# A change to a kernel

A Trainium2 kernel in raw Bass for eight cores. Each change is traced through the code before it is run; then its result is given, and at the end why.

## The inputs

The reference program's inputs, by name, type and shape, before any split over the cores:

~~~text
x: float32 [32, 100, 512]
ctx_4096: float32 [32, 1444, 512]
L0_attn_attn_qkvw: float32 [512, 1536]
L0_attn_attn_qkvb: float32 [1536]
L0_attn_attn_ow: float32 [512, 512]
L0_attn_attn_ob: float32 [512]
L0_xattn_wq: float32 [512, 512]
L0_xattn_wk: float32 [128, 512]
L0_xattn_wv: float32 [128, 512]
L0_xattn_wo: float32 [512, 512]
L0_xattn_ln_w: float32 [512]
L0_ffn_gate_wq: int32 [1792, 512]
L0_ffn_gate_scale: float32 [1792]
L0_ffn_up_wq: int32 [1792, 512]
L0_ffn_up_scale: float32 [1792]
L0_ffn_down_wq: int32 [512, 1792]
L0_ffn_down_scale: float32 [512]
~~~

## The kernel

This version passes the check below. Parts that the changes do not touch are left out, as marked.

~~~python
from contextlib import ExitStack
import concourse.bass as bass
from concourse import mybir
F32 = mybir.dt.float32
F32R = mybir.dt.float32r
I32 = mybir.dt.int32
ALU = mybir.AluOpType
ACT = mybir.ActivationFunctionType
AX = mybir.AxisListType
CORES, ALL_BATCHES = 8, 32
BATCH, SEQ, HID = ALL_BATCHES // CORES, 100, 512
TOK = BATCH * SEQ
CTX = 1444
HEADS, HD = 32, 16
KV = 8
REP = HEADS // KV
FFN = 1792
EARLY = 12
P = 128
CH = HID // P
EPS = 1e-5
SCALE = 0.25
VW = HD + 1
UN = [484, 480, 480]
UNITS = len(UN)
U0 = [sum(UN[:u]) for u in range(UNITS)]
UT = 4
KTN = [UN[k // UT] // UT for k in range(UNITS * UT)]
KT = len(KTN)
K0 = [sum(KTN[:k]) for k in range(KT)]
KTW, UW = max(KTN), max(UN)
TERMS = 3
STACK = TERMS * HD
PAIRS = 2
# ... lines 35 to 50 stand in the diff
        nc.tensor.matmul(out, ah, bh, start=first and n == 0, stop=False)
        nc.tensor.matmul(out, ah, bl, start=False, stop=False)
        last = nc.tensor.matmul(out, al, bh, start=False, stop=end and n == len(lhs) - 1)
    return last
# ... lines 55 to 87 stand in the diff
        done = nc.tensor.matmul(out[0:UNITS * REST, 0:UR], rest_queries[:, at:at + UNITS * REST], keys[:, R0[unit]:R0[unit] + UR],
                                start=unit == 0, stop=unit == UNITS - 1)
    return done
# ... lines 91 to 99 left out
    def bank(self, name):
        return self.uses[name] % self.banks
# ... lines 102 to 108 left out
def encode_schedule():
# ... lines 110 to 209 left out
    maxima(TAIL[4])
    steps += [("ctx_turned", BATCH * UNITS - 1), ("normed_turned", b)]
# ... lines 212 to 218 stand in the diff
    CTX_UNITS = BATCH * UNITS
    HALF_HEADS = HEADS // 2
    QUADS = HALF_HEADS // 4
    QUAD = (0, 2, 1, 3)
# ... lines 223 to 225 left out
    with ExitStack() as ctx:
        def sb(name, shape, dt):
            return ctx.enter_context(nc.sbuf_tensor("e_" + name, shape, dt))
        def sem(name):
            return ctx.enter_context(nc.semaphore("e_" + name))
# ... lines 231 to 234 left out
        ident = sb("ident", [P, P], F32)
        zeros = sb("zeros", [1, P], F32)
# ... lines 237 to 245 left out
        otok = sb("otok", [SEQ, HID], F32)
        hn = otok
# ... lines 248 to 254 stand in the diff
        stats = sb("stats", [SEQ, 6], F32)
        mv = sb("mv", [SEQ, 2], F32)
# ... lines 257 to 268 left out
        ps_s = ctx.enter_context(nc.psum_tensor("e_ps_s", [P, 4, 512], F32))
        ps_x = ctx.enter_context(nc.psum_tensor("e_ps_x", [P, 2, 512], F32))
# ... lines 271 to 302 left out
        x_read = [sem(f"x_read{i}") for i in range(2)]
        rsum_done = sem("rsum_done")
        oT_high = sem("oT_high")
# ... lines 306 to 318 left out
        kst0_ready = sem("kst0_ready")
        qst0_ready = sem("qst0_ready")
# ... lines 321 to 327 stand in the diff
        pieces = [wqkv[:, :, HID:2 * HID], wqkv[:, :, 0:HID], wqkv[:, :, 2 * HID:3 * HID], wout, wqT]
        before = [None, None, ("keys", CH - 1), ("queries", CH - 1), ("values", BATCH - 1)]
        first_use = {("keys", 0): 0, ("queries", 0): 1, ("values", 0): 2, ("project", 0): 3, ("early_queries", 0): 4}
# ... lines 331 to 338 left out
        def in_bank(head):
            chunk, rest = divmod(head, 8)
# ... lines 341 to 343 left out
        def highs(n):
# ... lines 345 to 353 left out
        def _(sp):
# ... lines 355 to 370 left out
            for h in range(2):
                rows = slice(2 * h, 2 * h + 2)
# ... lines 373 to 390 left out
            for step, *at in schedule:
# ... lines 392 to 410 left out
                elif step == "early_keys":
# ... lines 412 to 414 left out
                    load_key_stacks(nc.sync, kst0, kparts[0], 0, kst0_in)
                elif step == "early_queries" and at[0] == CH - 1:
                    for m in range(CH):
                        wait_read(sp, ("early_queries", m))
                    for part, q in enumerate((q0_h, q0_l)):
# ... lines 420 to 431 stand in the diff
            for i in range(2):
                sp.wait_ge(x1_sent[i], 16 * (BATCH // 2))
                sp.wait_ge(kp_sent[i], 2 * 16 * (CTX_UNITS // 2))
        @block.tensor
        def _(pe):
            def use(step):
                i = ring.bank(step)
                if ring.before(step) > 0:
                    pe.wait_ge(x_read[i], ring.before(step))
                return ps_x[:, i, :], x_full[i]
# ... lines 442 to 445 left out
            def features(step, slot, tokens=slice(0, TOK), chunks=range(CH)):
                out, full = use(step)
# ... lines 448 to 452 left out
            def hidden(step, left, slot):
                out, full = use(step)
                triple(nc, out[0:SEQ, :], left, [(w_h[:, slot, c, :], w_l[:, slot, c, :]) for c in range(CH)]).then_inc(full, 1)
            def turn_rows(step, src):
                out, full = use(step)
                for c in range(CH):
                    done = nc.tensor.transpose(out[:, c * SEQ:(c + 1) * SEQ], src[:, c * P:(c + 1) * P], ident[0:SEQ, 0:SEQ])
                done.then_inc(full, 1)
            def scores(b, n):
# ... lines 462 to 467 left out
                for two in range(2):
                    for m in range(2):
                        for r in range(2 * two, 2 * two + 2):
                            rows = slice(32 * r, 32 * r + 32)
                            done = nc.tensor.matmul(ps_s[0:SEQ, r, m * 2 * SEQ:(m + 1) * 2 * SEQ], qT[rows, 2 * n + m, batch(b)],
                                                    kdiag[rows, 2 * n + m, :, batch(b)], start=True, stop=True)
                    done.then_inc(s_full, 1)
            def turn(step):
# ... lines 476 to 478 left out
                out, full = use(step)
                for c in range(4):
                    done = nc.tensor.transpose(out[0:SEQ, c * SEQ:(c + 1) * SEQ], prob[:, n, in_bank(4 * QUAD[j] + c), :], ident[0:SEQ, 0:SEQ])
                done.then_inc(full, 1)
            def weigh(b, n, j):
# ... lines 484 to 487 left out
                for c in range(4):
                    done = nc.tensor.matmul(ps_o[32 * c:32 * c + VW, j, :], vself[:, b, HALF_HEADS * n + 4 * QUAD[j] + c, :],
# ... lines 490 to 515 left out
            def turn_values(step):
# ... lines 517 to 519 left out
                out, full = use(step)
                for t in range(UT):
                    done = nc.tensor.transpose(out[0:w, t * P:(t + 1) * P], vT[:, t * w:(t + 1) * w], ident[:, :])
# ... lines 523 to 526 left out
            for s in schedule:
# ... lines 528 to 560 left out
                elif step == "max":
                    if at[0] == 0:
                        pe.wait_ge(kst0_in, 16 * KST_DMAS)
                        pe.wait_ge(qst0_in, 16 * QST_DMAS)
                    _, pair, tile, unit = maximum(at[0])
# ... lines 566 to 574 stand in the diff
                    ctx_keys(*at)
                elif step == "ctx_values":
# ... lines 577 to 580 left out
        def _(act):
            def weights(piece, *half):
                slot = piece % 2
# ... lines 584 to 595 left out
            for s in schedule:
# ... lines 597 to 599 left out
                elif step == "inputs":
                    rows = slice(2 * at[0], 2 * at[0] + 2)
# ... lines 602 to 666 left out
        def _(dve):
# ... lines 668 to 705 left out
            for s in schedule:
# ... lines 707 to 771 left out
                elif step == "normed_turned":
                    dve.wait_ge(hT_high, at[0] + 1)
                    nc.vector.tensor_tensor(xT_l[:, :, batch(at[0])], tokens4(ps_x[:, ring.bank(s), :]),
                                            xT_h[:, :, batch(at[0])].bitcast(F32), ALU.subtract).then_inc(x_read[ring.bank(s)], 1)
                elif step == "early_queries":
                    m = at[0]
                    dve.wait_ge(q0_high, m + 1)
                    nc.vector.scalar_tensor_tensor(q0_l[:, m, :], ps_x[:, ring.bank(s), 0:SEQ], SCALE, q0_h[:, m, :].bitcast(F32),
                                                   ALU.mult, ALU.subtract).then_inc(x_read[ring.bank(s)], 1)
                elif step == "max":
                    n = at[0]
                    _, pair, tile, unit = maximum(n)
# ... lines 784 to 809 stand in the diff
            identity(nc, pool, ident[:, :], zeroed).then_inc(const_done, 1)
            nc.gpsimd.memset(vself[:, :, :, HD:VW], 1.0).then_inc(const_done, 1)
            nc.gpsimd.memset(vaug[:, :, :, :, HD:VW], 1.0).then_inc(const_done, 1)
# ... lines 813 to 815 left out
            for step, *at in schedule:
                if step == "split":
                    n = at[0]
                    u, c = divmod(n, CH)
# ... lines 820 to 831 left out
                elif step == "ctx_read":
                    u = at[0]
                    w = UN[u % UNITS]
# ... lines 835 to 837 left out
                    nc.gpsimd.tensor_tensor(kp_l[:, u % 2, 0:w], kp_l[:, u % 2, 0:w], kp_h[:, u % 2, 0:w].bitcast(F32),
                                            ALU.subtract).then_inc(kp_low, 1)
                elif step == "early_keys":
                    pool.wait_ge(w_split, 2 * len(pieces) + 1)
                    nc.gpsimd.memset(kst0[:, :, :].bitcast(F32), 1.0).then_inc(kst0_ready, 1)
# ... lines 843 to 849 stand in the diff
                    nc.gpsimd.memset(kst1[:, :, :].bitcast(F32), 1.0).then_inc(kst1_ones, 1)
                elif step == "scores" and at[1] == 1:
# ... lines 852 to 854 left out
                    nc.gpsimd.tensor_tensor(xb[:, b % 2, :], xb[:, b % 2, :], bout_b[:, :], ALU.add).then_inc(xb_done, 1)
# ... lines 856 to 867 left out
class FeedMemory:
    STAGES = 4
    HOLD = 4
    def __init__(self, nc, ctx):
        def sb(name, shape, dt):
            return ctx.enter_context(nc.sbuf_tensor("f_" + name, shape, dt))
# ... lines 874 to 891 left out
def feed_forward(nc, y, down_h, raw, lows, x2, x2T_h, x2T_l, gate_h, up_h, low_flag, gate_in, gscale, up_in, uscale, down_in, dscale, y_out):
    def build(m, ctx, minus_half, eps):
        def sb(name, shape, dt):
            return ctx.enter_context(nc.sbuf_tensor("f_" + name, shape, dt))
        def sem(name):
            return ctx.enter_context(nc.semaphore("f_" + name))
        TILES = FFN // P
        PIECES = 3
        STAGES = m.STAGES
        HOLD = m.HOLD
# ... lines 902 to 905 left out
        UNITS = [(tile, 0, BATCH - 1) for tile in range(PRE)] + [(tile, BATCH - 1, BATCH) for tile in range(PRE)]
# ... lines 907 to 1188 left out
def attend(nc, vaug, kst0, kst1, qst0, qrest0, kst1_in, kst1_ones, first_mrow_in, xT_h, xT_l, wq_h, wq_l, qparts, kparts, x1_in, wo, gate_in, up_in, down_in, size_scratch, x2, x2T_h, x2T_l, gate_h, up_h, low_flag, feed):
    with ExitStack() as ctx:
        def sb(name, shape, dt):
            return ctx.enter_context(nc.sbuf_tensor("c_" + name, shape, dt))
        def sem(name):
            return ctx.enter_context(nc.semaphore("c_" + name))
        HH = GROUPS * REP
        SLOTS = 3
        STEPS = PARTS * KT
        LEAD = 5
        AHEAD = 8
        QB = 2
        TILES = FFN // P
        PIECES = [("wo", c, None) for c in range(CH)] + [(kind, tile, src) for tile in range(TILES) for kind, src in
# ... lines 1203 to 1213 left out
        MX = 3
        with ExitStack() as before:
# ... lines 1216 to 1231 stand in the diff
        oT_h = sb("oT_h", [P, CH, SEQ], F32R)
        oT_l = sb("oT_l", [P, CH, SEQ], F32R)
# ... lines 1234 to 1245 left out
        size_col = sb("size_col", [P, 1], F32)
        size_row = sb("size_row", [1, P], F32)
# ... lines 1248 to 1254 stand in the diff
        zeroed = sem("zeroed")
        const_done = sem("const_done")
        q_zeroed = [sem(f"q_zeroed{b}") for b in range(QB)]
        k_ones = [None, kst1_ones] + [sem(f"k_ones{i}") for i in range(2, SLOTS)]
        kst_in = [sem("kst_in0"), kst1_in] + [sem(f"kst_in{i}") for i in range(2, SLOTS)]
        f_full = sem("f_full")
        q_high = sem("q_high")
        q_sent = sem("q_sent")
        qst_in = [sem(f"qst_in{b}") for b in range(QB)]
        mx_full = sem("mx_full")
# ... lines 1265 to 1271 stand in the diff
        mrow_in = sem("mrow_in")
        st_full = [sem(f"st_full{i}") for i in range(PAIRS)]
# ... lines 1274 to 1278 left out
        oT_full = sem("oT_full")
        oT_high = sem("oT_high")
        proj_full = sem("proj_full")
# ... lines 1282 to 1287 left out
        x2T_full = sem("x2T_full")
        x2T_high = sem("x2T_high")
# ... lines 1290 to 1299 left out
        def taken_by(s):
            if s < KT - LEAD:
                return MAXIMA + AHEAD + max(0, -(-(s + 1) * (MAXIMA - AHEAD) // (KT - LEAD)))
            return min(PARTS * MAXIMA, MAXIMA + -(-(s + 1 + LEAD) * MAXIMA // KT))
        def taken(s):
            return range(taken_by(s - 1), taken_by(s))
        def maxima_of(s):
            return next((h for h in range(1, PARTS) if taken_by(s - 2) < MAXIMA * (h + 1) <= taken_by(s - 1)), None)
# ... lines 1308 to 1314 stand in the diff
                parts[2] = [("out", h - 1)] + parts[2]
            if h % HALVES == 0 and h > 0 and k in AFTER:
                parts[2] = [(AFTER[k], h // HALVES - 1)] + parts[2]
            if s in (LOW_AT, FLAG_AT):
                parts[2] = parts[2] + [("low" if s == LOW_AT else "flag", 0)]
            return parts
        AFTER = {2: "o_turned", 4: "proj", 6: "norm", 7: "x2_turned"}
        NO_BANK = ("norm", "low", "flag")
        last = [("out", PARTS - 1)] + [(kind, BATCH - 1) for kind in AFTER.values()]
        first = []
# ... lines 1325 to 1329 left out
        def bank_of(use):
            return LAST_BANK if use in last else place[use] % MX
        def loads(n, slots):
            return n // slots + (n % slots > 0)
        def load_piece(queue, i):
            kind, at, src = PIECES[i]
            if kind == "wo":
                queue.dma_start(stage[:, i % STAGES, :].bitcast(F32), wo[:, at, :]).then_inc(piece_in[i % STAGES], 16)
            else:
                queue.dma_start(stage[:, i % STAGES, :], src[at]).then_inc(piece_in[i % STAGES], 16)
        block = ctx.enter_context(nc.Block())
        @block.sync
        def _(sp):
            def load_keys(h):
                b, part = divmod(h, HALVES)
# ... lines 1345 to 1356 stand in the diff
                load_query_stacks(nc.sync, qst[b % QB], qrest[b % QB], qparts, b, qst_in[b % QB])
            def load_maxima(h):
# ... lines 1359 to 1365 stand in the diff
                sp.dma_start(x1[:, :], x1_in[b]).then_inc(x1_in_sb, 16)
            def load_pieces(pieces):
# ... lines 1368 to 1371 left out
            def send_queries(m):
                sp.wait_ge(mx_read, place["features", m] + 1)
                for part, q in enumerate((q_h, q_l)):
                    sp.dma_start(qparts[part, 1:, m].rearrange("b p t -> p b t"),
# ... lines 1376 to 1404 left out
        def _(pe):
            def to_bank(use):
# ... lines 1407 to 1409 left out
                elif i >= MX:
                    pe.wait_ge(mx_read, i - MX + 1)
                return bank_of(use)
            def take_maximum(n):
                h, pair, tile, unit = maximum(n)
                b, part = divmod(h, HALVES)
                if n % MAXIMA == 0:
                    if b > 0:
                        pe.wait_ge(qst_in[b % QB], 16 * QST_DMAS * loads(b, QB))
                    pe.wait_ge(kst_in[h % SLOTS], 16 * KST_DMAS * loads(h, SLOTS))
# ... lines 1420 to 1428 stand in the diff
                at = slice(m * P, (m + 1) * P)
# ... lines 1430 to 1438 stand in the diff
                h, k = divmod(s, KT)
                if k == 0 and pair == 0:
                    if h == 0:
                        pe.wait_ge(first_mrow_in, 16 * MROW_DMAS)
                    else:
                        pe.wait_ge(mrow_in, 16 * MROW_DMAS * h)
# ... lines 1445 to 1453 stand in the diff
                b, part = divmod(h, HALVES)
                if k == 0 and h > 0:
                    pe.wait_ge(pv_read, h)
                for pair in range(PAIRS):
                    pe.wait_ge(exp_done[pair], s + 1)
                for c in range(GROUPS):
                    done = nc.tensor.matmul(ps_pv[32 * c:32 * c + VW, 0:REP * SEQ], vaug[0:KTN[k], b, k, GROUPS * part + c, :],
                                            prob[0:KTN[k], s % 2, c, :], start=k == 0, stop=k == KT - 1)
                done.then_inc(pv_done, 1)
            def turn_outputs(h):
                pe.wait_ge(pv_read, h + 1)
                bank = to_bank(("out", h))
                for i in range(REP):
                    done = nc.tensor.transpose(ps_mx[0:SEQ, bank, i * P:(i + 1) * P], oT[:, i * SEQ:(i + 1) * SEQ], ident[:, :])
                done.then_inc(o_full, 1)
            def turn_rows(step, src, full):
                bank = to_bank(step)
                for c in range(CH):
                    done = nc.tensor.transpose(ps_mx[:, bank, c * SEQ:(c + 1) * SEQ], src[:, c * P:(c + 1) * P], ident[0:SEQ, 0:SEQ])
# ... lines 1473 to 1476 left out
            def project(b):
# ... lines 1478 to 1481 left out
                triple(nc, ps_mx[0:SEQ, bank, :], [(oT_h[:, c, :], oT_l[:, c, :]) for c in range(CH)],
                       [(wo_h[:, c, :], wo_l[:, c, :]) for c in range(CH)]).then_inc(proj_full, 1)
            def turn_normed(b):
                pe.wait_ge(x2_done, b + 1)
                turn_rows(("x2_turned", b), x2[:, b, :], x2T_full)
            def nothing(at):
                pass
# ... lines 1489 to 1495 stand in the diff
                parts = step_work(s) if s < STEPS else [[]] * 4
                if s < STEPS:
                    scores(s, 0)
                for kind, at in parts[0] + parts[1]:
                    fill[kind](at)
                if s < STEPS:
                    scores(s, 1)
                for kind, at in parts[2]:
# ... lines 1504 to 1511 left out
            def x2_split():
                pe.wait_ge(mx_read, place["x2_turned", BATCH - 1] + 1)
# ... lines 1514 to 1518 left out
        def _(act):
            def read_output(h):
                act.wait_ge(pv_done, KT * (h + 1))
# ... lines 1522 to 1527 stand in the diff
                    act.wait_ge(st_full[pair], s + 1)
                    if s >= 2:
                        act.wait_ge(pv_done, s - 1)
                    nc.scalar.activation(prob[0:KTN[k], s % 2, 2 * pair:2 * pair + 2, :], ps_st[0:KTN[k], pair, :, 0:REP * SEQ],
# ... lines 1532 to 1537 stand in the diff
                        act.wait_ge(piece_kept, kept(i))
                        load_piece(nc.scalar, i + STAGES)
# ... lines 1540 to 1548 left out
        def _(dve):
            def take_maximum(n):
                h, pair, tile, unit = maximum(n)
                bank = bank_of(("max", n))
                dve.wait_ge(mx_full, n - MAXIMA + 1)
# ... lines 1554 to 1560 stand in the diff
                if n % MAXIMA == MAXIMA - 1:
# ... lines 1562 to 1569 stand in the diff
                nc.vector.tensor_scalar(q_h[:, m, SEQ:TOK], scores, SCALE, None, ALU.mult).then_inc(q_high, 1)
                dve.wait_ge(q_high, m + 1)
                nc.vector.scalar_tensor_tensor(q_l[:, m, SEQ:TOK], scores, SCALE, q_h[:, m, SEQ:TOK].bitcast(F32),
# ... lines 1573 to 1591 stand in the diff
                if h > 0:
                    dve.wait_ge(mx_read, place["out", h - 1] + 1)
                nc.vector.reciprocal(rsum[:, :].rearrange("p (i c) -> p i c", i=REP), o[:, :, :, HD]).then_inc(rsum_done, 1)
                dve.wait_ge(rsum_done, h + 1)
                b, part = divmod(h, HALVES)
                if b > 0:
                    dve.wait_ge(oT_full, b)
                nc.vector.tensor_tensor(otok[:, part].rearrange("p (c i d) -> p i c d", c=GROUPS, i=REP), o[:, :, :, 0:HD],
                                        rsum[:, :].rearrange("p (i c) -> p i c", i=REP).unsqueeze(3).to_broadcast([SEQ, REP, GROUPS, HD]),
                                        ALU.mult).then_inc(mx_read, 1)
# ... lines 1602 to 1609 stand in the diff
                if b > 0:
                    dve.wait_ge(proj_full, b)
                split_turned(("o_turned", b), oT_full, oT_high, oT_h[:, :, :], oT_l[:, :, :])
            def split_normed(b):
                tokens = slice(b * SEQ, (b + 1) * SEQ)
                if b == 0:
                    dve.wait_ge(q_sent, 2 * 16 * CH)
                split_turned(("x2_turned", b), x2T_full, x2T_high, x2T_h[:, :, tokens], x2T_l[:, :, tokens])
            def residual(b):
                dve.wait_ge(proj_full, b + 1)
# ... lines 1620 to 1648 left out
        def _(pool):
            identity(nc, pool, ident[:, :], zeroed).then_inc(const_done, 1)
            nc.gpsimd.memset(minus_half[:, :], -0.5).then_inc(const_done, 1)
# ... lines 1652 to 1662 stand in the diff
                if kind != "wo":
                    if at == 0:
                        pool.wait_ge(f_full, CH)
                    high = gate_h if kind == "gate" else up_h
                    nc.gpsimd.tensor_copy(high[:, at, :], stage[:, i % STAGES, :]).then_inc(piece_kept, 1)
# ... lines 1668 to 1671 left out
                nc.gpsimd.tensor_tensor(wo_l[:, at, :], piece, wo_h[:, at, :].bitcast(F32), ALU.subtract).then_inc(piece_kept, 1)
# ... lines 1673 to 1690 left out
def program(nc, x, xT, ctxT, wqkv, bqk, bv, wout, bout, wqT, lnw, wkvT, head_mask, wo, gate, gscale, up, uscale, down, dscale, y):
    def scratch(name, shape, dt):
        return nc.dram_tensor(name, shape, dt, kind="Internal").ap()
    x1 = scratch("x1_scratch", (BATCH, SEQ, HID), F32)
    qparts = scratch("qparts_scratch", (2, BATCH, CH, P, SEQ), F32)
    kparts = scratch("kparts_scratch", (BATCH, 2, P, CTX), F32)
    low = scratch("low_scratch", (P, 1), F32)
    with ExitStack() as ctx:
        def sb(name, shape, dt):
            return ctx.enter_context(nc.sbuf_tensor(name, shape, dt))
# ... lines 1701 to 1703 left out
        vaug = sb("vaug", [KTW, BATCH, KT, KV, VW], F32)
        with ExitStack() as before:
            def early(name, shape):
                return before.enter_context(nc.sbuf_tensor(name, shape, F32))
            y_sb = early("y_sb", [SEQ, BATCH, HID])
            down_h = before.enter_context(nc.sbuf_tensor("f_down_h", [P, FFN // P, HID], F32R))
        with ExitStack() as before:
            stage = early("e_stage", [P, 3, 2 * HID])
            xT_f = early("e_xT_f", [P, CH, TOK])
            bv_b = early("e_bv_b", [SEQ, HID])
            bqk_b = early("e_bqk_b", [P, 2 * CH])
# ... lines 1715 to 1728 stand in the diff
        with ExitStack() as before:
            xT_h = before.enter_context(nc.sbuf_tensor("e_xT_h", [P, CH, TOK], F32R))
            xT_l = before.enter_context(nc.sbuf_tensor("e_xT_l", [P, CH, TOK], F32R))
            w_h = before.enter_context(nc.sbuf_tensor("e_w_h", [P, 2, CH, HID], F32R))
            w_l = before.enter_context(nc.sbuf_tensor("e_w_l", [P, 2, CH, HID], F32R))
            xb = early("e_xb", [SEQ, 2, HID])
        gate_h = sb("gate_h", [P, EARLY, HID], F32R)
        up_h = sb("up_h", [P, EARLY, HID], F32R)
# ... lines 1737 to 1743 stand in the diff
        x2T_l = sb("x2T_l", [P, CH, TOK], F32R)
        low_flag = sb("low_flag", [1, 1], I32)
        attend(nc, vaug, kst0, kst1, qst0, qrest0, kst1_in, kst1_ones, mrow_in, xT_h, xT_l, w_h[:, 0], w_l[:, 0], qparts, kparts, x1, wo,
               gate, up, down, low, x2, x2T_h, x2T_l, gate_h, up_h, low_flag,
               feed_forward(nc, y_sb, down_h, raw, lows, x2, x2T_h, x2T_l, gate_h, up_h, low_flag, gate, gscale, up, uscale, down, dscale, y))
# ... lines 1749 to 1783 left out
        for core in range(CORES):
# ... lines 1785 to 1790 left out
~~~

## The check

Each version is built for the chip and then run in the instruction-level simulator with its race detector on. The run must end, and the outputs must be finite and agree with the reference within bounds. A version can fail by a data race, a semaphore race, a deadlock, NaN or inf, wrong values, a read of memory that it has not written, or a refusal by the build. The simulator fills memory that was never written with NaN and refuses most reads of bytes that still belong to an earlier tile.

## Change 1, to the kernel above

~~~diff
--- before.py
+++ after.py
@@ -35,16 +35,18 @@
 HALVES = KV // (2 * PAIRS)
 GROUPS = 2 * PAIRS
 PARTS = BATCH * HALVES
-COLS = 2 * REP * SEQ
-FULL, REST = divmod(COLS, P)
-PER_PAIR = FULL * UNITS + 1
-MAXIMA = PAIRS * PER_PAIR
+ROW = 64
+COLS = REP * SEQ
+GROUP_FULL, GROUP_REST = divmod(COLS, P)
+FULL, REST = 2 * GROUP_FULL, 2 * GROUP_REST
+PER_PAIR = FULL * UNITS
+MAXIMA = PAIRS * (PER_PAIR + 1)
 UR = CTX // UNITS + 1
 R0 = [0, UR, CTX - UR]
 REST_COLS = (2 * UNITS - 1) * REST
-MROW_DMAS = 2 * (PAIRS + 1)
+MROW_DMAS = 2 * 2 * 2
 KST_DMAS = 2 * TERMS
-QST_DMAS = 2 * TERMS + TERMS
+QST_DMAS = 2 * 2 * TERMS
 def triple(nc, out, lhs, rhs, first=True, end=True):
     last = None
     for n, ((ah, al), (bh, bl)) in enumerate(zip(lhs, rhs)):
@@ -55,33 +57,43 @@
 def load_key_stacks(queue, keys, kparts, part, loaded):
     for group in range(2):
         for r, kind in enumerate((0, 0, 1)):
-            at = STACK * group + HD * r
+            at = ROW * group + HD * r
             src = kparts[kind].rearrange("(h a g d) k -> h g d a k", h=HALVES, a=PAIRS, g=2)
             queue.dma_start(keys[at:at + HD].bitcast(F32), src[part, group]).then_inc(loaded, 16)
 def load_query_stacks(queue, queries, rest_queries, qparts, b, loaded):
     for group in range(2):
         for r, kind in enumerate((0, 1, 0)):
-            at = STACK * group + HD * r
+            at = ROW * group + HD * r
             src = qparts[kind, b].rearrange("a (g d i) t -> g d a (i t)", g=2, i=REP)[group]
-            cols = slice(group * REP * SEQ, (group + 1) * REP * SEQ)
-            queue.dma_start(queries[at:at + HD, :, cols].bitcast(F32), src).then_inc(loaded, 16)
-            if group == 1:
-                rest = rest_queries[at:at + HD, :, (UNITS - 1) * REST:UNITS * REST].bitcast(F32)
-                queue.dma_start(rest, src[:, :, REP * SEQ - REST:REP * SEQ]).then_inc(loaded, 16)
-def load_maxima_rows(queue, queries, part, high, low, loaded):
-    for r, (rows, rest) in enumerate((high, low)):
-        to = queries[2 * STACK + r:2 * STACK + r + 1, part * PAIRS:(part + 1) * PAIRS, :].bitcast(F32)
+            queue.dma_start(queries[at:at + HD, :, :].bitcast(F32), src).then_inc(loaded, 16)
+            first = (UNITS - 1) * REST + group * GROUP_REST
+            rest = rest_queries[at:at + HD, :, first:first + GROUP_REST].bitcast(F32)
+            queue.dma_start(rest, src[:, :, GROUP_FULL * P:COLS]).then_inc(loaded, 16)
+def load_maxima_rows(queue, queries, part, rows, rest, loaded):
+    for group in range(2):
+        at = ROW * group + STACK
+        to = queries[at:at + 2, part * PAIRS:(part + 1) * PAIRS, :].bitcast(F32)
         for a in range(PAIRS):
-            queue.dma_start(to[:, a, 0:FULL * P], rows[a * FULL:(a + 1) * FULL, :].bitcast(F32)).then_inc(loaded, 16)
-        queue.dma_start(to[:, :, FULL * P:COLS], rest[:, :].bitcast(F32)).then_inc(loaded, 16)
+            first = (group * PAIRS + a) * 2 * GROUP_FULL
+            queue.dma_start(to[:, a, 0:GROUP_FULL * P], rows[first:first + 2 * GROUP_FULL, :].bitcast(F32)).then_inc(loaded, 16)
+            queue.dma_start(to[:, a, GROUP_FULL * P:COLS], rest[a:a + 1, :, group * GROUP_REST:(group + 1) * GROUP_REST].bitcast(F32)
+                            ).then_inc(loaded, 16)
+def column(pair, tile):
+    group, tile = divmod(tile, GROUP_FULL)
+    return (group * PAIRS + pair) * GROUP_FULL + tile
 def maximum(n):
-    h, rest = divmod(n, MAXIMA)
-    pair, rest = divmod(rest, PER_PAIR)
-    tile, unit = divmod(rest, UNITS)
-    return h, pair, tile, unit
+    h, i = divmod(n, MAXIMA)
+    if i >= PAIRS * PER_PAIR:
+        return h, i - PAIRS * PER_PAIR, FULL, 0
+    pair, i = divmod(i, PER_PAIR)
+    i, group = divmod(i, 2)
+    tile, unit = divmod(i, UNITS)
+    return h, pair, group * GROUP_FULL + tile, unit
 def scores_to_reduce(nc, out, queries, rest_queries, keys, tile, unit):
     if tile < FULL:
-        return nc.tensor.matmul(out[:, 0:UN[unit]], queries[:, tile * P:(tile + 1) * P], keys[:, U0[unit]:U0[unit] + UN[unit]],
+        group, tile = divmod(tile, GROUP_FULL)
+        rows = slice(ROW * group, ROW * group + STACK)
+        return nc.tensor.matmul(out[:, 0:UN[unit]], queries[rows, tile * P:(tile + 1) * P], keys[rows, U0[unit]:U0[unit] + UN[unit]],
                                 start=True, stop=True)
     for unit in range(UNITS):
         at = (UNITS - 1 - unit) * REST
@@ -212,7 +224,7 @@
     assert reduced == MAXIMA
     return steps
 def encode(nc, x, xT, ctxT, wqkv, bqk, bv, wout, bout, wqT, lnw, wkvT, head_mask, stage, xT_f, bv_b, bqk_b, mask, prob, xT_h, xT_l, w_h, w_l, xb,
-           vaug, kst0, kst1, qst0, qrest0, mrow_h, mrow_l, mrest_h, mrest_l, kst1_in, kst1_ones, mrow_in, x1_out, qparts, kparts):
+           vaug, kst0, kst1, qst0, qrest0, mrow, mrest, kst1_in, kst1_ones, mrow_in, x1_out, qparts, kparts):
     schedule = encode_schedule()
     ring = Ring([s for s in schedule if s[0] in ("keys", "queries", "values", "turn", "tokens", "tokens_turned", "project",
                                                 "normed_turned", "ctx_turned", "early_queries", "max", "turn_maxima")], 2)
@@ -248,7 +260,8 @@
         oT_h = sb("oT_h", [P, CH, SEQ], F32R)
         oT_l = sb("oT_l", [P, CH, SEQ], F32R)
         q0_h, q0_l = oT_h, oT_l
-        pmax = sb("pmax", [P, PAIRS, FULL, UNITS], F32)
+        pmax = sb("pmax", [P, PAIRS * FULL, UNITS], F32)
+        nsplit = sb("nsplit", [P, 2 * PAIRS, 2, GROUP_FULL], F32R)
         prest = sb("prest", [UNITS * REST, PAIRS], F32)
         nmax = sb("nmax", [P, PAIRS * FULL], F32)
         nrest = sb("nrest", [PAIRS, REST], F32)
@@ -321,7 +334,8 @@
         kst0_in = sem("kst0_in")
         qst0_in = sem("qst0_in")
         nmax_done = sem("nmax_done")
-        mhi_done = sem("mhi_done")
+        nhigh_done = sem("nhigh_done")
+        nsplit_done = sem("nsplit_done")
         nrest_done = sem("nrest_done")
         mrest_high = sem("mrest_high")
         mrest_done = sem("mrest_done")
@@ -420,12 +434,12 @@
                         sp.dma_start(qparts[part, 0].rearrange("c p t -> p c t"), q[:, :, :].bitcast(F32)).then_inc(q0_sent, 16)
                 elif step == "load_queries":
                     sp.wait_ge(q0_sent, 2 * 16)
-                    sp.wait_ge(qst0_ready, 2)
+                    sp.wait_ge(qst0_ready, 1)
                     load_query_stacks(nc.sync, qst0, qrest0, qparts, 0, qst0_in)
                 elif step == "turn_maxima":
                     wait_read(sp, ("turn_maxima", 0))
                     sp.wait_ge(mrest_done, 1)
-                    load_maxima_rows(nc.sync, qst0, 0, (mrow_h, mrest_h), (mrow_l, mrest_l), mrow_in)
+                    load_maxima_rows(nc.sync, qst0, 0, mrow, mrest, mrow_in)
                 elif step == "second_keys":
                     sp.wait_ge(kst1_ones, 1)
                     load_key_stacks(nc.sync, kst1, kparts[0], 1, kst1_in)
@@ -566,9 +580,9 @@
                     out, full = use(s)
                     scores_to_reduce(nc, out, qst0[:, pair, :], qrest0[:, pair, :], kst0[:, pair, :], tile, unit).then_inc(full, 1)
                 elif step == "turn_maxima":
-                    pe.wait_ge(nmax_done, 1)
+                    pe.wait_ge(nsplit_done, 1)
                     out, full = use(s)
-                    nc.tensor.transpose(out[0:PAIRS * FULL, 0:P], nmax[:, :], ident[:, :])
+                    nc.tensor.transpose(out[0:2 * PAIRS * FULL, 0:P], nsplit[:, :, :, :].rearrange("p g r t -> p (g r t)").bitcast(F32), ident[:, :])
                     nc.tensor.transpose(out[0:PAIRS, P:P + UNITS * REST], prest[:, :], ident[0:UNITS * REST, 0:UNITS * REST]
                                         ).then_inc(full, 1)
                 elif step == "ctx":
@@ -784,26 +798,29 @@
                     scores = ps_x[:, ring.bank(s), :]
                     wait_full(dve, s)
                     if tile < FULL:
-                        nc.vector.reduce_max(pmax[:, pair, tile, unit:unit + 1], scores[:, 0:UN[unit]], AX.X).then_inc(x_read[ring.bank(s)], 1)
+                        nc.vector.reduce_max(pmax[:, column(pair, tile), unit:unit + 1], scores[:, 0:UN[unit]], AX.X).then_inc(x_read[ring.bank(s)], 1)
                     else:
                         nc.vector.reduce_max(prest[:, pair:pair + 1], scores[0:UNITS * REST, 0:UR], AX.X).then_inc(x_read[ring.bank(s)], 1)
                     if n == MAXIMA - 1:
                         wait_read(dve, ("max", n - 1))
                         wait_read(dve, ("max", n))
-                        nc.vector.tensor_reduce(nmax[:, :].rearrange("p (a t) -> p a t", a=PAIRS), pmax[:, :, :, :], AX.X, ALU.max,
+                        nc.vector.tensor_reduce(nmax[:, :], pmax[:, :, :], AX.X, ALU.max,
                                                 negate=True).then_inc(nmax_done, 1)
+                        dve.wait_ge(nmax_done, 1)
+                        nc.vector.tensor_copy(nsplit[:, :, 0, :], nmax[:, :].rearrange("p (g t) -> p g t", t=GROUP_FULL)).then_inc(nhigh_done, 1)
+                        dve.wait_ge(nhigh_done, 1)
+                        nc.vector.tensor_tensor(nsplit[:, :, 1, :], nmax[:, :].rearrange("p (g t) -> p g t", t=GROUP_FULL),
+                                                nsplit[:, :, 0, :].bitcast(F32), ALU.subtract).then_inc(nsplit_done, 1)
                 elif step == "turn_maxima":
-                    turned = ps_x[0:PAIRS * FULL, ring.bank(s), 0:P]
+                    turned = ps_x[0:2 * PAIRS * FULL, ring.bank(s), 0:P]
                     rest = ps_x[0:PAIRS, ring.bank(s), P:P + UNITS * REST].rearrange("p (u c) -> p c u", u=UNITS)
                     wait_full(dve, s)
-                    nc.vector.tensor_copy(mrow_h[:, :], turned).then_inc(mhi_done, 1)
                     nc.vector.tensor_reduce(nrest[:, :], rest, AX.X, ALU.max, negate=True).then_inc(nrest_done, 1)
-                    dve.wait_ge(mhi_done, 1)
                     dve.wait_ge(nrest_done, 1)
-                    nc.vector.tensor_tensor(mrow_l[:, :], turned, mrow_h[:, :].bitcast(F32), ALU.subtract).then_inc(x_read[ring.bank(s)], 1)
-                    nc.vector.tensor_copy(mrest_h[:, :], nrest[:, :]).then_inc(mrest_high, 1)
+                    nc.vector.tensor_copy(mrow[:, :], turned).then_inc(x_read[ring.bank(s)], 1)
+                    nc.vector.tensor_copy(mrest[:, 0, :], nrest[:, :]).then_inc(mrest_high, 1)
                     dve.wait_ge(mrest_high, 1)
-                    nc.vector.tensor_tensor(mrest_l[:, :], nrest[:, :], mrest_h[:, :].bitcast(F32), ALU.subtract).then_inc(mrest_done, 1)
+                    nc.vector.tensor_tensor(mrest[:, 1, :], nrest[:, :], mrest[:, 0, :].bitcast(F32), ALU.subtract).then_inc(mrest_done, 1)
         @block.gpsimd
         def _(pool):
             nc.gpsimd.memset(zeros[:, :], 0.0).then_inc(const_done, 1)
@@ -843,7 +860,6 @@
                     pool.wait_ge(in_split, 2)
                     wait_read(pool, ("queries", CH - 1))
                     wait_read(pool, ("values", BATCH - 1))
-                    nc.gpsimd.memset(qst0[:, :, :].bitcast(F32), 0.0).then_inc(qst0_ready, 1)
                     nc.gpsimd.memset(qrest0[:, :, :].bitcast(F32), 0.0).then_inc(qst0_ready, 1)
                 elif step == "second_keys":
                     wait_full(pool, ("turn", BATCH - 1, 1, QUADS - 1))
@@ -1216,16 +1232,16 @@
             memory = FeedMemory(nc, before)
         kst = [kst0, kst1] + [sb(f"kst{i}", [P, PAIRS, CTX], F32R) for i in range(2, SLOTS)]
         qst = [qst0] + [sb(f"qst{b}", [P, KV // 2, COLS], F32R) for b in range(1, QB)]
+        sb("spare1", [P, KV // 2 * COLS], F32)
         qrest = [qrest0] + [sb(f"qrest{b}", [P, KV // 2, REST_COLS], F32R) for b in range(1, QB)]
         prob = sb("prob", [KTW, 2, GROUPS, REP * SEQ], F32)
-        pmax = sb("pmax", [P, 2, PAIRS, FULL, UNITS], F32)
+        pmax = sb("pmax", [P, 2, PAIRS * FULL, UNITS], F32)
         prest = sb("prest", [UNITS * REST, 2, PAIRS], F32)
         nmax = sb("nmax", [P, PAIRS * FULL], F32)
         nrest = sb("nrest", [PAIRS, REST], F32)
-        mrow_h = sb("mrow_h", [PAIRS * FULL, P], F32R)
-        mrow_l = sb("mrow_l", [PAIRS * FULL, P], F32R)
-        mrest_h = sb("mrest_h", [PAIRS, REST], F32R)
-        mrest_l = sb("mrest_l", [PAIRS, REST], F32R)
+        nsplit = sb("nsplit", [P, 2 * PAIRS, 2, GROUP_FULL], F32R)
+        mrow = sb("mrow", [2 * PAIRS * FULL, P], F32R)
+        mrest = sb("mrest", [PAIRS, 2, REST], F32R)
         oT = sb("oT", [P, REP * SEQ], F32)
         rsum = sb("rsum", [SEQ, HH], F32)
         otok = sb("otok", [SEQ, HALVES, HID // HALVES], F32)
@@ -1248,7 +1264,8 @@
         size_most = sb("size_most", [1, 1], F32)
         ident = sb("ident", [P, P], F32)
         q_h, q_l = x2T_h, x2T_l
-        zeros = qrest0[0:1, :, :].rearrange("p a n -> p (a n)")
+        zeros = qrest0[0:1, :, :].rearrange("p a n -> p (a n)")[:, UNITS * REST:UNITS * REST + P]
+        finite = qrest0[0:1, :, :].rearrange("p a n -> p (a n)")[:, 0:COLS]
         ps_st = ctx.enter_context(nc.psum_tensor("c_ps_st", [P, PAIRS, 2, 512], F32))
         ps_mx = ctx.enter_context(nc.psum_tensor("c_ps_mx", [P, MX, 512], F32))
         ps_pv = ctx.enter_context(nc.psum_tensor("c_ps_pv", [P, 512], F32))
@@ -1265,7 +1282,8 @@
         mx_read = sem("mx_read")
         nmax_done = sem("nmax_done")
         m_full = sem("m_full")
-        mhi_done = sem("mhi_done")
+        nhigh_done = sem("nhigh_done")
+        nsplit_done = sem("nsplit_done")
         nrest_done = sem("nrest_done")
         mrest_high = sem("mrest_high")
         mrest_done = sem("mrest_done")
@@ -1308,7 +1326,7 @@
         def step_work(s):
             h, k = divmod(s, KT)
             now = [("max", n) for n in taken(s)]
-            parts = [now[0:1], now[1:2], now[2:3], now[3:]]
+            parts = [now[0:2], [], now[2:], []]
             if maxima_of(s):
                 parts[1] = parts[1] + [("turn", maxima_of(s))]
             if k == 1 and h > 0:
@@ -1345,12 +1363,14 @@
                 if h >= SLOTS:
                     for i in range(PAIRS):
                         sp.wait_ge(st_full[i], KT * (h - SLOTS + 1))
+                elif h > 1:
+                    sp.wait_ge(k_ones[h], 1)
                 load_key_stacks(nc.sync, kst[h % SLOTS], kparts[b], part, kst_in[h % SLOTS])
             def load_queries(b):
                 if b == 1:
                     sp.wait_ge(q_sent, 2 * 16 * CH)
                 if b < QB:
-                    sp.wait_ge(q_zeroed[b], 2)
+                    sp.wait_ge(q_zeroed[b], 1)
                 else:
                     for i in range(PAIRS):
                         sp.wait_ge(st_full[i], KT * HALVES * (b - QB + 1))
@@ -1359,7 +1379,7 @@
                 b, part = divmod(h, HALVES)
                 sp.wait_ge(mx_read, place["turn", h] + 1)
                 sp.wait_ge(mrest_done, h)
-                load_maxima_rows(nc.sync, qst[b % QB], part, (mrow_h, mrest_h), (mrow_l, mrest_l), mrow_in)
+                load_maxima_rows(nc.sync, qst[b % QB], part, mrow, mrest, mrow_in)
             def load_x1(b):
                 if b > 0:
                     sp.wait_ge(mx_read, place["proj", b - 1] + 1)
@@ -1420,9 +1440,8 @@
                 bank = to_bank(("max", n))
                 if n % MAXIMA == 0 and h < SLOTS:
                     pe.wait_ge(k_ones[h], 1)
-                rows = slice(0, P if b < QB else 2 * STACK)
                 at = part * PAIRS + pair
-                scores_to_reduce(nc, ps_mx[:, bank, :], qst[b % QB][rows, at, :], qrest[b % QB][rows, at, :], kst[h % SLOTS][rows, pair, :],
+                scores_to_reduce(nc, ps_mx[:, bank, :], qst[b % QB][:, at, :], qrest[b % QB][:, at, :], kst[h % SLOTS][:, pair, :],
                                  tile, unit).then_inc(mx_full, 1)
             def features(m):
                 bank = to_bank(("features", m))
@@ -1430,9 +1449,10 @@
                 triple(nc, ps_mx[:, bank, 0:TOK - SEQ], [(wq_h[:, c, at], wq_l[:, c, at]) for c in range(CH)],
                        [(xT_h[:, c, SEQ:TOK], xT_l[:, c, SEQ:TOK]) for c in range(CH)]).then_inc(f_full, 1)
             def turn_maxima(h):
-                pe.wait_ge(nmax_done, h)
+                pe.wait_ge(nsplit_done, h)
                 bank = to_bank(("turn", h))
-                nc.tensor.transpose(ps_mx[0:PAIRS * FULL, bank, 0:P], nmax[:, :], ident[:, :])
+                nc.tensor.transpose(ps_mx[0:2 * PAIRS * FULL, bank, 0:P], nsplit[:, :, :, :].rearrange("p g r t -> p (g r t)").bitcast(F32),
+                                    ident[:, :])
                 nc.tensor.transpose(ps_mx[0:PAIRS, bank, P:P + UNITS * REST], prest[:, h % 2, :],
                                     ident[0:UNITS * REST, 0:UNITS * REST]).then_inc(m_full, 1)
             def scores(s, pair):
@@ -1445,9 +1465,9 @@
                 if s > 0:
                     pe.wait_ge(exp_done[pair], s)
                 for group in range(2):
-                    done = nc.tensor.matmul(ps_st[0:KTN[k], pair, group, 0:REP * SEQ], kst[h % SLOTS][:, pair, K0[k]:K0[k] + KTN[k]],
-                                            qst[h // HALVES % QB][:, h % HALVES * PAIRS + pair, group * REP * SEQ:(group + 1) * REP * SEQ],
-                                            start=True, stop=True)
+                    rows = slice(ROW * group, ROW * group + STACK + 2)
+                    done = nc.tensor.matmul(ps_st[0:KTN[k], pair, group, 0:COLS], kst[h % SLOTS][rows, pair, K0[k]:K0[k] + KTN[k]],
+                                            qst[h // HALVES % QB][rows, h % HALVES * PAIRS + pair, :], start=True, stop=True)
                 done.then_inc(st_full[pair], 1)
             def values(s):
                 h, k = divmod(s, KT)
@@ -1489,7 +1509,7 @@
             fill = {"features": features, "max": take_maximum, "turn": turn_maxima, "out": turn_outputs, "o_turned": turn_tokens, "proj": project,
                     "x2_turned": turn_normed, "norm": nothing, "low": nothing, "flag": nothing}
             pe.wait_ge(const_done, 3)
-            nc.tensor.matmul(ps_pv[:, 0:REP * SEQ], zeros[:, 0:P], zeros[:, 0:REP * SEQ], start=True, stop=True)
+            nc.tensor.matmul(ps_pv[:, 0:REP * SEQ], zeros, finite, start=True, stop=True)
             for kind, at in first:
                 fill[kind](at)
             for s in range(STEPS + 1):
@@ -1522,6 +1542,19 @@
                 if h > 0:
                     act.wait_ge(o_full, h)
                 nc.scalar.copy(oT[:, :], ps_pv[:, 0:REP * SEQ]).then_inc(pv_read, 1)
+            def turned_high(step, full, high_done, high):
+                kind, b = step
+                act.wait_ge(full, b + 1)
+                nc.scalar.copy(high, ps_mx[:, bank_of(step), 0:CH * SEQ].rearrange("p (c q) -> p c q", c=CH)).then_inc(high_done, 1)
+            def tokens_high(b):
+                if b > 0:
+                    act.wait_ge(proj_full, b)
+                turned_high(("o_turned", b), oT_full, oT_high, oT_h[:, :, :])
+            def normed_high(b):
+                if b == 0:
+                    act.wait_ge(q_sent, 2 * 16 * CH)
+                turned_high(("x2_turned", b), x2T_full, x2T_high, x2T_h[:, :, b * SEQ:(b + 1) * SEQ])
+            highs = {"o_turned": tokens_high, "x2_turned": normed_high}
             for s in range(STEPS):
                 h, k = divmod(s, KT)
                 for pair in range(PAIRS):
@@ -1532,6 +1565,9 @@
                                          ACT.Exp).then_inc(exp_done[pair], 1)
                 if k == 0 and h > 0:
                     read_output(h - 1)
+                for kind, at in step_work(s)[2]:
+                    if kind in ("o_turned", "x2_turned"):
+                        highs[kind](at)
                 for i in range(CH, len(PIECES)):
                     if square_at(i) + 1 == s and i + STAGES < len(PIECES):
                         act.wait_ge(squared, i - CH + 1)
@@ -1554,7 +1590,7 @@
                 if n % MAXIMA == 0 and h > 2:
                     dve.wait_ge(m_full, h - 2)
                 if tile < FULL:
-                    out, scores = pmax[:, h % 2, pair, tile, unit:unit + 1], ps_mx[:, bank, 0:UN[unit]]
+                    out, scores = pmax[:, h % 2, column(pair, tile), unit:unit + 1], ps_mx[:, bank, 0:UN[unit]]
                 else:
                     out, scores = prest[:, h % 2, pair:pair + 1], ps_mx[0:UNITS * REST, bank, 0:UR]
                 nc.vector.reduce_max(out, scores, AX.X).then_inc(mx_read, 1)
@@ -1562,8 +1598,12 @@
                     dve.wait_ge(mx_read, place["max", n] + 1)
                     if h > 1:
                         dve.wait_ge(m_full, h - 1)
-                    nc.vector.tensor_reduce(nmax[:, :].rearrange("p (a t) -> p a t", a=PAIRS), pmax[:, h % 2], AX.X, ALU.max,
-                                            negate=True).then_inc(nmax_done, 1)
+                    nc.vector.tensor_reduce(nmax[:, :], pmax[:, h % 2], AX.X, ALU.max, negate=True).then_inc(nmax_done, 1)
+                    dve.wait_ge(nmax_done, h)
+                    nc.vector.tensor_copy(nsplit[:, :, 0, :], nmax[:, :].rearrange("p (g t) -> p g t", t=GROUP_FULL)).then_inc(nhigh_done, 1)
+                    dve.wait_ge(nhigh_done, h)
+                    nc.vector.tensor_tensor(nsplit[:, :, 1, :], nmax[:, :].rearrange("p (g t) -> p g t", t=GROUP_FULL),
+                                            nsplit[:, :, 0, :].bitcast(F32), ALU.subtract).then_inc(nsplit_done, 1)
             def split_features(m):
                 scores = ps_mx[:, bank_of(("features", m)), 0:TOK - SEQ]
                 dve.wait_ge(f_full, m + 1)
@@ -1573,19 +1613,17 @@
                                                ALU.mult, ALU.subtract).then_inc(mx_read, 1)
             def split_maxima(h):
                 bank = bank_of(("turn", h))
-                turned = ps_mx[0:PAIRS * FULL, bank, 0:P]
+                turned = ps_mx[0:2 * PAIRS * FULL, bank, 0:P]
                 rest = ps_mx[0:PAIRS, bank, P:P + UNITS * REST].rearrange("p (u c) -> p c u", u=UNITS)
                 dve.wait_ge(m_full, h)
                 if h > 1:
                     dve.wait_ge(mrow_in, 16 * MROW_DMAS * (h - 1))
-                nc.vector.tensor_copy(mrow_h[:, :], turned).then_inc(mhi_done, 1)
                 nc.vector.tensor_reduce(nrest[:, :], rest, AX.X, ALU.max, negate=True).then_inc(nrest_done, 1)
-                dve.wait_ge(mhi_done, h)
                 dve.wait_ge(nrest_done, h)
-                nc.vector.tensor_tensor(mrow_l[:, :], turned, mrow_h[:, :].bitcast(F32), ALU.subtract).then_inc(mx_read, 1)
-                nc.vector.tensor_copy(mrest_h[:, :], nrest[:, :]).then_inc(mrest_high, 1)
+                nc.vector.tensor_copy(mrow[:, :], turned).then_inc(mx_read, 1)
+                nc.vector.tensor_copy(mrest[:, 0, :], nrest[:, :]).then_inc(mrest_high, 1)
                 dve.wait_ge(mrest_high, h)
-                nc.vector.tensor_tensor(mrest_l[:, :], nrest[:, :], mrest_h[:, :].bitcast(F32), ALU.subtract).then_inc(mrest_done, 1)
+                nc.vector.tensor_tensor(mrest[:, 1, :], nrest[:, :], mrest[:, 0, :].bitcast(F32), ALU.subtract).then_inc(mrest_done, 1)
             def outputs(h):
                 o = ps_mx[0:SEQ, bank_of(("out", h)), :].rearrange("p (i c v) -> p i c v", i=REP, c=GROUPS)
                 dve.wait_ge(o_full, h + 1)
@@ -1602,8 +1640,9 @@
             def split_turned(step, full, high_done, high, low):
                 kind, b = step
                 turned = ps_mx[:, bank_of(step), 0:CH * SEQ].rearrange("p (c q) -> p c q", c=CH)
-                dve.wait_ge(full, b + 1)
-                nc.vector.tensor_copy(high, turned).then_inc(high_done, 1)
+                if b == BATCH - 1:
+                    dve.wait_ge(full, b + 1)
+                    nc.vector.tensor_copy(high, turned).then_inc(high_done, 1)
                 dve.wait_ge(high_done, b + 1)
                 nc.vector.tensor_tensor(low, turned, high.bitcast(F32), ALU.subtract).then_inc(mx_read, 1)
             def split_tokens(b):
@@ -1652,11 +1691,10 @@
             nc.gpsimd.memset(eps[:, :], EPS).then_inc(const_done, 1)
             pool.wait_ge(const_done, 3)
             for slot in range(2, SLOTS):
-                nc.gpsimd.memset(kst[slot][2 * STACK:P].bitcast(F32), 1.0).then_inc(k_ones[slot], 1)
+                nc.gpsimd.memset(kst[slot][:, :, :].bitcast(F32), 1.0).then_inc(k_ones[slot], 1)
                 pool.wait_ge(k_ones[slot], 1)
             for b in range(1, QB):
                 nc.gpsimd.memset(qrest[b][:, :, :].bitcast(F32), 0.0).then_inc(q_zeroed[b], 1)
-                nc.gpsimd.memset(qst[b][:, :, :].bitcast(F32), 0.0).then_inc(q_zeroed[b], 1)
             def keep(i):
                 kind, at, _ = PIECES[i]
                 pool.wait_ge(piece_in[i % STAGES], 16 * (i // STAGES + 1))
@@ -1715,14 +1753,14 @@
             mask = early("e_mask", [P, 2])
         kst0 = sb("kst0", [P, PAIRS, CTX], F32R)
         qst0 = sb("qst0", [P, KV // 2, COLS], F32R)
+        sb("spare0", [P, KV // 2 * COLS], F32)
         qrest0 = sb("qrest0", [P, KV // 2, REST_COLS], F32R)
         with ExitStack() as before:
             prob = early("e_prob", [SEQ, 2, HEADS // 2, SEQ])
         kst1 = sb("kst1", [P, PAIRS, CTX], F32R)
-        mrow_h = sb("mrow0_h", [PAIRS * FULL, P], F32R)
-        mrow_l = sb("mrow0_l", [PAIRS * FULL, P], F32R)
-        mrest_h = sb("mrest0_h", [PAIRS, REST], F32R)
-        mrest_l = sb("mrest0_l", [PAIRS, REST], F32R)
+        mrow = sb("mrow0", [2 * PAIRS * FULL, P], F32R)
+        mrest = sb("mrest0", [PAIRS, 2, REST], F32R)
+        sb("spare2", [P, P], F32)
         kst1_in = ctx.enter_context(nc.semaphore("kst1_in"))
         kst1_ones = ctx.enter_context(nc.semaphore("kst1_ones"))
         mrow_in = ctx.enter_context(nc.semaphore("mrow0_in"))
@@ -1737,7 +1775,7 @@
         with ExitStack() as before:
             early("e_over", [P, 2 * CH * TOK + 4 * CH * HID + 2 * HID - 2 * EARLY * HID])
             encode(nc, x, xT, ctxT, wqkv, bqk, bv, wout, bout, wqT, lnw, wkvT, head_mask, stage, xT_f, bv_b, bqk_b, mask, prob, xT_h, xT_l,
-                   w_h, w_l, xb, vaug, kst0, kst1, qst0, qrest0, mrow_h, mrow_l, mrest_h, mrest_l, kst1_in, kst1_ones, mrow_in,
+                   w_h, w_l, xb, vaug, kst0, kst1, qst0, qrest0, mrow, mrest, kst1_in, kst1_ones, mrow_in,
                    x1, qparts, kparts)
         x2 = sb("x2", [SEQ, BATCH, HID], F32)
         x2T_h = sb("x2T_h", [P, CH, TOK], F32R)
~~~

### Trace

1. Hunks in order.
   - Constants: `ROW` 64, `COLS` 400, `GROUP_FULL, GROUP_REST` = 3, 16, `FULL` 6, `REST` 32, `PER_PAIR` 18, `MAXIMA` 2·19 = 38 (38 before), `MROW_DMAS` 8, `QST_DMAS` 12.
   - Loaders: group stacks at partitions 0 and 64, maxima rows at 48–49 and 112–113; new `column`; `maximum` alternates groups and puts the rests last; `scores_to_reduce` slices 48 rows.
   - encode: `pmax` reshaped, `nsplit` added, semaphores `nhigh_done` and `nsplit_done`, `qst0_ready` waits for 1, one `mrow`/`mrest` pair, `qst0` memset removed.
   - attend buffers: `qst` halved with `spare1`; `zeros` narrowed; `finite` added.
   - attend steps: maxima regrouped in `parts`; SP waits on `k_ones`; `q_zeroed` 1; row-sliced matmuls; highs of `o_turned`/`x2_turned` moved to ACT; `kst[2]` memset whole.
   - program: `spare0`, `spare2`, `mrow0`, `mrest0`.

2. Do the DMA counts match the loops? Queries: 2 groups × 3 kinds × 2 DMAs = 12. Maxima: 2 groups × 2 pairs × 2 = 8. Both constants agree. The query source `src` is [16, 4, 400] and so is `queries[at:at+HD, :, :]`. The rest copies columns 384–399 into 64–79 (group 0) or 80–95 (group 1).

3. Are the tiles enumerated once each? i=0 gives group 0, tile 0, unit 0; i=1 group 1, tile 0, unit 0; i=17 has i//2=8, so tile 2, unit 2, group 1. n=36 and 37 give pairs 0 and 1 with tile 6. `column` maps tile 3 of pair 0 to (1·2+0)·3 = 6, and tile 5 of pair 1 to 11. Twelve distinct columns fill `pmax`.

4. Do the maxima rows arrive in the right order? `nsplit` flattens to row g·6+r·3+t, 24 columns, transposed into 24 partitions; `mrow` is [24, 128]. The load starts at (group·2+a)·6 and moves [6,128] into [2,384], 768 elements each: r selects the target row, t·128+p the column. The shapes differ, but the earlier code already copied [6,128] into [1,768]. No operand is printed with a later dimension stepping partitions. The builder's exact lowering of 6 against 2 partitions is not printed; the element order is right. The rest [1,2,16] into [2,16] keeps 32 elements, and columns 384–399 complete the 400.

5. The `qst0` memset is gone: is any unwritten byte read? Maxima read `slice(ROW * group, ROW * group + STACK)`, rows 0–47 and 64–111, all loaded. Scores read 50 rows; the last two come from `load_maxima_rows`, gated by `pe.wait_ge(first_mrow_in, 16 * MROW_DMAS)` or `mrow_in`. Rows 50–63 and 114–127 of `qst` are never read. The rest matmul does read all 128 rows, but of `qrest`, still memset, against keys whose unused rows are 1.0: `kst0`, `kst1` and now `kst[slot][:, :, :]` are filled whole. Every operand there is finite, and the zeros separate the groups.

6. The wider `kst[2]` memset now covers rows the key DMA writes. For h=2, `sp.wait_ge(k_ones[h], 1)` precedes the load; h=1 was loaded in encode, h≥3 waits on `st_full`. That order is held. For `qrest[1]`, one memset remains and the wait is 1; for `qst0_ready` likewise. The surviving pool memset follows the same waits on `w_split`, `in_split`, `queries` and `values`, so the aliased early buffers stay protected when SP writes `qst0`.

7. Is `zeros` still zero? Row 0 of `qrest0` now carries data at columns 64–79 of each 160-column block. The slice is flat 96–223: columns 96–159 of block 0 and 0–63 of block 1, ending just before 224, where data starts. `finite` does contain data, loaded before encode's first maximum, so zero times finite gives the zero fill. The reload for b=2 waits for `st_full`, which PE raises long after this matmul.

8. Are 48- and 50-row matmuls at partition 64 legal, and can two row tiles meet in a PSUM bank? The Trainium skill (TensorE page) asks for start partitions 0/32/64/96, and K ≤ 64 fits. The PSUM page warns that different row tiles must not write one bank together. Scores put groups 0 and 1 in `ps_st[..., group, ...]`, 512 fp32 each, so separate banks. Maxima share the 3 banks (2 in encode) with the other uses in turn, and reuse waits for the read. One `st_full` on the later matmul suffices because matmuls complete in order, as the TensorE page says.

9. Does PE transpose a complete `nsplit`? In attend DVE waits `mx_read` for the last maximum, then `nmax_done` h, `nhigh_done` h, and finally increments `nsplit_done`; PE waits `nsplit_done` h. The overwrite for the next h is held by `m_full` h−1, which also covers `nmax` and `prest`. In `split_maxima`, `nrest_done` is waited before the `mrow` copy raises `mx_read`, so both bank reads are finished. `mrow` and `mrest` are rewritten only after `mrow_in` 128·(h−1). Rounding is equivalent: the high part is F32R already, the low part rounds once, and the later copy is idempotent.

10. ACT now writes `oT_h` and `x2T_h` for b=0..2. `step_work(s)[2]` contains `AFTER` kinds for h=2, 4, 6, hence b=0, 1, 2; b=3 sits in `last`, and DVE handles it by `if b == BATCH - 1`. Could two incrementers confuse `oT_high`? DVE waits for 3 at b=2 before its own increment at b=3, so the sequence is ordered. Overwriting `oT_h` waits `proj_full` b; `x2T_h`, which is `q_h`, waits `q_sent`. DVE reads the bank only after `high_done`, so the two readers do not collide, and it raises `mx_read` afterwards.

11. Can this ACT wait close a cycle? Take s=26 (h=2, k=2). ACT first finishes both exps of s, fed by scores that PE issues before `parts[2]`. It then waits `oT_full`, which PE raises in `parts[2]` of the same step. `turn_tokens` needs the outputs taken at k=1 and a free bank, both from DVE. DVE needs ACT only for that same high. At k=7 the transpose needs `x2_done`, whose norm step is at k=6; parts of that chain are left out. ACT's piece loads come after, and nothing printed makes x2 need them.

12. Does the regrouping upset the order? `[now[0:2], [], now[2:], []]` keeps all maxima and puts the turn after the first two; bank order comes from the same step list, and the turn waits on maxima finished earlier.

13. Space: `qst0` 6400 + `spare0` 6400 = 12800, as before; `mrow0` + `mrest0` + `spare2` = 512+256+512 = 1280, as before. In attend 768+96 replaces 1280. encode gains 96 bytes, and its total cannot be formed.

14. Weighing: no fault was found. The riskiest new access is the unzeroed `qst`, closed by the 50-row slice together with the `mrow_in` wait; next is ACT's write of `oT_h`, closed by `act.wait_ge(proj_full, b)`. What remains is the builder's handling of the [6,128] to [2,384] copy and unprinted uses of `zeros`. The forecast is a pass.

Verdict before the run: it passes the check (chance of passing: 84 in 100).

### Result

The version passed the check.

## Why change 1 passed

A near version failed with a data race:

~~~text
RaceCondition: Single-core race (core 0)
READ(e_xT_h) without proper synchronization with prior op WRITE(e_prob) which is DVE instruction #86, but this READ is only synchronized with DVE instructions through #84.
Prior Instruction I-2137 : DVE TensorTensor wait:S[e_x_full1]>=18 out=[dt.float32@e_prob_set+2400:[[3200, 100], [1, 800]]] in=[dt.float32@e_ps_s_set+1024:[[2048, 100], [512, 2], [1, 400]], dt.float32@e_smax_set+24:[[32, 100], [1, 8], [0, 100]]] op=AluOpType.subtract  update:S[e_s_read]++1
[cut]
~~~

From that version to this one:

~~~diff
--- before.py
+++ after.py
@@ -1761,4 +1761,5 @@
         mrow = sb("mrow0", [2 * PAIRS * FULL, P], F32R)
         mrest = sb("mrest0", [PAIRS, 2, REST], F32R)
+        sb("spare2", [P, P], F32)
         kst1_in = ctx.enter_context(nc.semaphore("kst1_in"))
         kst1_ones = ctx.enter_context(nc.semaphore("kst1_ones"))
~~~

The most fragile point is layout, not arithmetic. `e_prob` is released before `kst1`, `mrow0`, `mrest0` and then `e_xT_h` are placed. It takes 2·16·100·4 = 12800 bytes per partition. `kst1` takes 2·1444·4 = 11552. The old four rows added 512+512+128+128 = 1280, reaching 12832. The new `mrow0` and `mrest0` add only 512+256 = 768, reaching 12320, so stacked placement would put the first 480 bytes of `e_xT_h` on the tail of `e_prob`. `sb("spare2", [P, P], F32)` adds 512 and restores 12832.

The near version differs only by that line. Its message reports a READ of `e_xT_h` against a WRITE of `e_prob` by I-2137. That write covers elements 2400 to 3199 of a 3200-element row, and the overlap would begin at element 3080. The read is ordered only through DVE #84, the write is #86. The reading instruction is cut.

The rule comes from the message: two accesses by different engines to the same bytes under two names, at least one of them a write, need synchronization between them. Stacked placement is inferred from the code, and the message fits it. In the kernel before the change, the 1280 bytes of rows kept the two apart.

On a chip. No chip run of this version is shown, and a pass in the simulator leaves that open.

The trace in hindsight. The forecast was right. Step 13 came nearest: it recounts 1280 correctly but treats it as space, and never says that these bytes keep `e_xT_h` off `e_prob`. Step 14 accordingly names the unzeroed `qst` as riskiest, not this layout.

Step 9 is false in "which also covers `nmax` and `prest`". `prest[:, h % 2]` is written before the wait on `m_full` h−1. Its guard is `dve.wait_ge(m_full, h - 2)` at the first maximum, for h above 2. The conclusion survives.

The pass settles, for the simulator, the doubt in step 4 over the [6,128] to [2,384] copy. Step 11 rested partly on left-out lines; no deadlock occurred.

To carry over. When a change shrinks buffers that are placed over a released buffer, add up the bytes to where the next buffer starts and compare with the released buffer's end; a spare allocation that nobody reads can be what keeps two live ranges apart.
